# A change to a kernel

A Trainium2 kernel in Tile for eight cores. Each change is traced through the code before it is run; then its result is given, and at the end why.

## The reference

~~~python
import numpy as np
import jax
import jax.numpy as jnp
def _softmax(x, axis=-1):
    return jax.nn.softmax(x, axis=axis)
def _gelu(x):
    return jax.nn.gelu(x, approximate=True)
def _silu(x):
    return jax.nn.silu(x)
def _sigmoid(x):
    return jax.nn.sigmoid(x)
def _layernorm(x, axis=-1, eps=1e-05):
    m = jnp.mean(x, axis=axis, keepdims=True)
    v = jnp.var(x, axis=axis, keepdims=True)
    return (x - m) / jnp.sqrt(v + eps)
def _scatter_add(tgt, idx, src, axis=0):
    return tgt.at[idx].add(src)
def _segment_sum(src, seg, n):
    return jax.ops.segment_sum(src, seg, n)
kernel_name = 'mk_prb_d1_jaxref_r8_678f8f'
def setup_float32(seed: int=0):
    np.random.seed(seed)
    _w = jnp.asarray
    def _L0_attn_setup():
        import jax, jax.numpy as jnp
        import numpy as np
        B, T, H = (4, 512, 256)
        G_EPS = 0.5
        LN_EPS = 1e-05
        INIT_STD = 0.02
        def _g_log(x):
            return jnp.where(x >= 0, jnp.log(jax.nn.relu(x) + G_EPS), -jax.nn.softplus(-x))
        key = jax.random.key(0)
        ks = jax.random.split(key, 4)
        return {'hidden_states': jax.random.normal(ks[0], (B, T, H), jnp.float32), 'W_z': jax.random.normal(ks[1], (H, H), jnp.float32) * INIT_STD, 'b_z': jnp.zeros((H,), jnp.float32), 'W_h': jax.random.normal(ks[2], (H, H), jnp.float32) * INIT_STD, 'b_h': jnp.zeros((H,), jnp.float32), 'ln_w': jnp.ones((H,), jnp.float32), 'ln_b': jnp.zeros((H,), jnp.float32), 'h0': jax.random.normal(ks[3], (H,), jnp.float32) * INIT_STD}
    _L0_attn_in = _L0_attn_setup()
    def _L0_ffn_setup():
        import jax, jax.numpy as jnp
        import numpy as np
        NUM_EXPERTS = 8
        TOP_K = 2
        HIDDEN = 256
        FFN = 704
        BATCH, SEQ = (2, 128)
        key = jax.random.key(0)
        ks = jax.random.split(key, 5)
        scale = 0.02
        hidden_states = jax.random.normal(ks[0], (BATCH, SEQ, HIDDEN), dtype=jnp.float32)
        w_gate = jax.random.normal(ks[1], (NUM_EXPERTS, HIDDEN), dtype=jnp.float32) * scale
        w1 = jax.random.normal(ks[2], (NUM_EXPERTS, FFN, HIDDEN), dtype=jnp.float32) * scale
        w2 = jax.random.normal(ks[3], (NUM_EXPERTS, HIDDEN, FFN), dtype=jnp.float32) * scale
        w3 = jax.random.normal(ks[4], (NUM_EXPERTS, FFN, HIDDEN), dtype=jnp.float32) * scale
        return {'hidden_states': hidden_states, 'w_gate': w_gate, 'w1': w1, 'w2': w2, 'w3': w3}
    _L0_ffn_in = _L0_ffn_setup()
    _d = {'L0_attn_hidden_states': _L0_attn_in['hidden_states'], 'L0_attn_W_z': _L0_attn_in['W_z'], 'L0_attn_b_z': _L0_attn_in['b_z'], 'L0_attn_W_h': _L0_attn_in['W_h'], 'L0_attn_b_h': _L0_attn_in['b_h'], 'L0_attn_ln_w': _L0_attn_in['ln_w'], 'L0_attn_ln_b': _L0_attn_in['ln_b'], 'L0_attn_h0': _L0_attn_in['h0'], 'L0_ffn_w_gate': _L0_ffn_in['w_gate'], 'L0_ffn_w1': _L0_ffn_in['w1'], 'L0_ffn_w2': _L0_ffn_in['w2'], 'L0_ffn_w3': _L0_ffn_in['w3']}
    _x0 = _d['L0_attn_hidden_states']
    _d['L0_attn_hidden_states'] = jax.random.normal(jax.random.fold_in(jax.random.key(0), 1), (2, 1024, 256), dtype=_x0.dtype)
    del _x0
    return _d
def reference_float32(L0_attn_hidden_states, L0_attn_W_z, L0_attn_b_z, L0_attn_W_h, L0_attn_b_h, L0_attn_ln_w, L0_attn_ln_b, L0_attn_h0, L0_ffn_w_gate, L0_ffn_w1, L0_ffn_w2, L0_ffn_w3):
    def _L0_attn_ref(hidden_states, W_z, b_z, W_h, b_h, ln_w, ln_b, h0):
        import jax, jax.numpy as jnp
        import numpy as np
        B, T, H = (4, 512, 256)
        G_EPS = 0.5
        LN_EPS = 1e-05
        INIT_STD = 0.02
        def _g_log(x):
            return jnp.where(x >= 0, jnp.log(jax.nn.relu(x) + G_EPS), -jax.nn.softplus(-x))
        Bc, Tc, Hc = hidden_states.shape
        k = hidden_states @ W_z.T + b_z
        log_z = -jax.nn.softplus(-k)
        log_coeffs = -jax.nn.softplus(k)
        log_tilde_h = _g_log(hidden_states @ W_h.T + b_h)
        log_h0 = jnp.broadcast_to(_g_log(h0), (Bc, 1, Hc))
        log_values = jnp.concatenate([log_h0, log_z + log_tilde_h], axis=1)
        a_star = jnp.pad(jnp.cumsum(log_coeffs, axis=-1), ((0, 0), (1, 0), (0, 0)))
        log_h = a_star + jax.lax.cumlogsumexp(log_values - a_star, axis=1)
        log_h = (log_h - log_h.mean()) / jnp.std(log_h, ddof=1)
        h = jnp.exp(log_h)[:, 1:, :]
        x = h + hidden_states
        mu = x.mean(axis=-1, keepdims=True)
        var = x.var(axis=-1, keepdims=True)
        return (x - mu) * jax.lax.rsqrt(var + LN_EPS) * ln_w + ln_b
    def _L0_ffn_ref(hidden_states, w_gate, w1, w2, w3):
        import jax, jax.numpy as jnp
        import numpy as np
        NUM_EXPERTS = 8
        TOP_K = 2
        HIDDEN = 256
        FFN = 704
        BATCH, SEQ = (2, 128)
        B, S, D = hidden_states.shape
        x = hidden_states.reshape(-1, D)
        router_logits = x @ w_gate.T
        routing_weights = jax.nn.softmax(router_logits.astype(jnp.float32), axis=-1)
        routing_weights, selected_experts = jax.lax.top_k(routing_weights, TOP_K)
        routing_weights = routing_weights / jnp.sum(routing_weights, axis=-1, keepdims=True)
        routing_weights = routing_weights.astype(x.dtype)
        out = jnp.zeros_like(x)
        for e in range(NUM_EXPERTS):
            expert_weight = jnp.sum(routing_weights * (selected_experts == e), axis=-1, keepdims=True)
            h = jax.nn.silu(x @ w1[e].T) * (x @ w3[e].T)
            out = out + h @ w2[e].T * expert_weight
        return out.reshape(B, S, D)
    x = L0_attn_hidden_states
    xn = _layernorm(x, axis=-1)
    x = x + _L0_attn_ref(xn, L0_attn_W_z, L0_attn_b_z, L0_attn_W_h, L0_attn_b_h, L0_attn_ln_w, L0_attn_ln_b, L0_attn_h0) + _L0_ffn_ref(xn, L0_ffn_w_gate, L0_ffn_w1, L0_ffn_w2, L0_ffn_w3)
    return x
_drawn_inputs = setup_float32
def setup_float32(seed=0):
    import zlib
    import numpy as np
    out = dict(_drawn_inputs(seed))
    spreads = {'L0_attn_b_z': (0.0, 1.18),
     'L0_attn_b_h': (0.0, 0.939),
     'L0_attn_ln_w': (1.0, 0.2),
     'L0_attn_ln_b': (0.0, 0.389)}
    factors = {'L0_attn_h0': 64.0,
     'L0_ffn_w_gate': 6.286,
     'L0_ffn_w1': 5.52,
     'L0_ffn_w2': 5.451,
     'L0_ffn_w3': 5.452,
     'L0_attn_W_h': 6.592}
    for name, (base, spread) in spreads.items():
        noise = np.random.default_rng([zlib.crc32(name.encode()), seed]).standard_normal(out[name].shape)
        drawn = base * np.exp(spread * noise) if base else spread * noise
        out[name] = jnp.asarray(drawn.astype(out[name].dtype))
    for name, factor in factors.items():
        out[name] = (out[name] * factor).astype(out[name].dtype)
    return out
def setup_inputs():
    return {k: jnp.asarray(v).astype(jnp.bfloat16) for k, v in setup_float32(0).items()}
def reference(**inputs):
    out = reference_float32(**{k: v.astype(jnp.float32) for k, v in inputs.items()})
    return jax.tree.map(lambda v: v.astype(jnp.bfloat16), out)
~~~

## The kernel

This version passes the check below.

~~~python
import numpy as np
import concourse.bass as bass
from concourse import mybir
from concourse.replica_groups import PhysicalAddress, get_dma_mask_from_physical, logical_to_physical_core_id
from contextlib import ExitStack
G = [list(range(8))]
C = 96
NTOT = 2 * 1025 * 256
UNB = (NTOT / (NTOT - 1)) ** 0.5
BF = mybir.dt.bfloat16
F32 = mybir.dt.float32
F32R = mybir.dt.float32r
U32 = mybir.dt.uint32
A = mybir.AluOpType
AF = mybir.ActivationFunctionType
AX = mybir.AxisListType
ET = mybir.EngineType
ENGS = mybir.ALL_ENGINES
LNEXP = "natural_log_exp_and_others"
SILU = "silu_and_others"
def input_shard_spec():
    return {"L0_attn_hidden_states": (("core_a",), ("core_b", "hbm"), None)}
def kernel(tc, ins, outs):
    nc = tc.nc
    V, S, PE, GP, SY = nc.vector, nc.scalar, nc.tensor, nc.gpsimd, nc.sync
    x = ins["L0_attn_hidden_states"]
    out = outs[0]
    with ExitStack() as ctx:
        wk = ctx.enter_context(tc.sbuf_pool(name="wk", bufs=1))
        gp = ctx.enter_context(tc.sbuf_pool(name="gp", bufs=4))
        gc = ctx.enter_context(tc.sbuf_pool(name="gc", bufs=6))
        ps_l = ctx.enter_context(tc.psum_pool(name="ps_l", bufs=1))
        ps_b = ctx.enter_context(tc.psum_pool(name="ps_b", bufs=7))
        ctx.enter_context(tc.manual_schedule())
        def T(shape, dt, name):
            return wk.tile(shape, dt, name=name)
        def pb(shape, dt=F32):
            return ps_b.tile(shape, dt, name="pb")
        xt = T([128, 2, 256], BF, "xt")
        S.dma_start(out=xt[:], in_=x[0].rearrange("(n p) d -> p n d", p=128))
        S.preload_act_table_set(LNEXP)
        pid = SY.partition_id()
        w1, w2, w3 = ins["L0_ffn_w1"], ins["L0_ffn_w2"], ins["L0_ffn_w3"]
        mine = lambda w: w[bass.ds(pid, 1), :, :].rearrange("a r c -> (a r) c")
        wa = T([128, 2, 2, 704], BF, "wa")
        wb = T([128, 6, 256], BF, "wb")
        SY.dma_start_transpose(out=wa[:, :, 0, :], in_=mine(w3))
        SY.dma_start_transpose(out=wa[:, :, 1, :], in_=mine(w1))
        SY.dma_start_transpose(out=wb[:, 0:5, :], in_=mine(w2)[:, 0:640])
        w2r = T([128, 2, 64], BF, "w2r")
        SY.dma_start(out=w2r[:], in_=mine(w2)[:, 640:704].rearrange("(h p) f -> p h f", p=128))
        wg = T([128, 256], BF, "wg")
        brow = T([128, 2, 256], BF, "brow")
        epsc = T([128, 1], F32, "epsc")
        onesb = T([128, 256], BF, "onesb")
        V.memset(onesb[:], 1.0)
        V.memset(wg[:], 0.0)
        V.memset(brow[:], 0.0)
        V.memset(epsc[:], 1e-5)
        negb = T([128, 256], BF, "negb")
        V.memset(negb[:], -1.0)
        finf = [T([128, 8, 128], F32, f"fin{n}") for n in range(2)]
        fin = [f[:].bitcast(BF) for f in finf]
        V.memset(finf[0][:], 0.0)
        S.dma_start(out=wg[0:8, :], in_=ins["L0_ffn_w_gate"][:, :])
        wz = T([128, 2, 256], BF, "wz")
        wh = T([128, 2, 256], BF, "wh")
        S.dma_start(out=wz[:], in_=ins["L0_attn_W_z"][:, :].rearrange("(h p) d -> p h d", p=128))
        S.dma_start(out=brow[0:1, 0, :], in_=ins["L0_attn_b_z"][:].unsqueeze(0))
        S.dma_start(out=wh[:], in_=ins["L0_attn_W_h"][:, :].rearrange("(h p) d -> p h d", p=128))
        S.dma_start(out=brow[0:1, 1, :], in_=ins["L0_attn_b_h"][:].unsqueeze(0))
        h0 = T([128, 2], BF, "h0")
        SY.dma_start(out=h0[:], in_=ins["L0_attn_h0"][:].rearrange("(h p) -> p h", p=128))
        tab = np.full((8, 9), -1e30, np.float32)
        tab[:, 8] = 0.0
        for r in range(8):
            for q in range(8):
                if q // 4 == r // 4 and q < r:
                    tab[r, q] = 0.0
        table = nc.inline_tensor(tab, name="carry_mask")
        cmask = T([128, 9], F32, "cmask")
        SY.dma_start(out=cmask[:], in_=table[bass.ds(pid, 1), :].to_broadcast([128, 9]))
        lnw = T([128, 256], BF, "lnw")
        lnb = T([128, 256], BF, "lnb")
        SY.dma_start(out=lnw[:], in_=ins["L0_attn_ln_w"][:].unsqueeze(0).to_broadcast([128, 256]))
        SY.dma_start(out=lnb[:], in_=ins["L0_attn_ln_b"][:].unsqueeze(0).to_broadcast([128, 256]))
        onesf = T([128, 256], F32, "onesf")
        onesr = T([128, 128], F32R, "onesr")
        identr = T([128, 128], F32R, "identr")
        onesn = T([128, 128], F32, "onesn")
        ident = T([128, 128], BF, "ident")
        identf = T([128, 128], F32, "identf")
        triSf = T([128, 128], F32R, "triSf")
        triS = T([128, 128], BF, "triS")
        iot = T([128, C, 8], BF, "iot")
        iota8 = T([128, 8], F32, "iota8")
        GP.affine_select(out=ident[:], in_=onesb[:, 0:128], pattern=[[-1, 128]], compare_op=A.is_equal, fill=0.0, base=0, channel_multiplier=1)
        GP.affine_select(out=triS[:], in_=onesb[:, 0:128], pattern=[[1, 128]], compare_op=A.is_gt, fill=0.0, base=0, channel_multiplier=-1)
        GP.iota(out=iota8[:], pattern=[[1, 8]], base=0, channel_multiplier=0, allow_small_or_imprecise_dtypes=True)
        GP.iota(out=iot[:], pattern=[[1, C], [0, 8]], base=1, channel_multiplier=0, allow_small_or_imprecise_dtypes=True)
        GP.memset(onesf[:], 1.0)
        GP.affine_select(out=triSf[:], in_=onesb[:, 0:128], pattern=[[1, 128]], compare_op=A.is_gt, fill=0.0, base=0, channel_multiplier=-1)
        GP.tensor_copy(identf[:], ident[:])
        GP.tensor_copy(identr[:], ident[:])
        GP.tensor_copy(onesr[:], onesb[:, 0:128])
        GP.memset(onesn[:], UNB / NTOT)
        ntri = T([128, 256], F32R, "ntri")
        wsum = T([128, 2], F32, "wsum")
        gt = T([128, 6, 2, 4 * C], BF, "gt")
        mhalf = T([128, 1], F32, "mhalf")
        GP.memset(mhalf[:], -0.5)
        zero = T([128, 256], F32, "zero")
        GP.memset(zero[:], 0.0)
        GP.memset(gt[0:64, 5], 0.0)
        GP.memset(wb[0:64, 5, :], 0.0)
        def warm(k):
            p = pb([128, 256])
            for _ in range(k):
                PE.matmul(p[:], lhsT=onesb[:, 0:128], rhs=onesb[:], start=True, stop=True)
        warm(10)
        st = T([128, 2, 6], F32, "st")
        mv = T([128, 2, 2], F32, "mv")
        for n in range(2):
            V.bn_stats(out=st[:, n, :], in_=xt[:, n, :])
        for n in range(2):
            V.bn_aggr(out=mv[:, n, :], in_=st[:, n, :])
        rstd = T([128, 2], F32, "rstd")
        pxT = pb([128, 2, 256], BF)
        for n in range(2):
            for dk in range(2):
                PE.transpose(pxT[:, dk, n * 128 : (n + 1) * 128], xt[:, n, dk * 128 : (dk + 1) * 128], ident[:])
        xT = T([128, 2, 256], BF, "xT")
        V.tensor_copy(xT[:], pxT[:])
        S.activation(rstd[:], mv[:, :, 1], AF.Ln, bias=epsc[:])
        S.activation(rstd[:], rstd[:], AF.Exp, scale=-0.5)
        pg_ = pb([128, 2, 128], BF)
        for dk in range(2):
            PE.transpose(pg_[:, dk, :], wg[:, dk * 128 : (dk + 1) * 128], ident[:])
        warm(2)
        wgT = T([128, 2, 8], BF, "wgT")
        V.tensor_copy(wgT[:], pg_[:, :, 0:8])
        lg = pb([128, 3, 8])
        for dk in range(2):
            PE.matmul(lg[:, 2, :], lhsT=onesb[:, 0:128], rhs=wgT[:, dk, :], start=dk == 0, stop=dk == 1)
        for n in range(2):
            for dk in range(2):
                PE.matmul(lg[:, n, :], lhsT=xT[:, dk, n * 128 : (n + 1) * 128], rhs=wgT[:, dk, :], start=dk == 0, stop=dk == 1)
        gs = T([128, 8], F32, "gs")
        xn = T([128, 2, 256], BF, "xn")
        for n in range(2):
            V.tensor_scalar(out=xn[:, n, :], in0=xt[:, n, :], scalar1=mv[:, n, 0:1], scalar2=rstd[:, n : n + 1], op0=A.subtract, op1=A.mult)
        V.tensor_copy(gs[:], lg[:, 2, :])
        def transpose4(src, name):
            p = pb([128, 2, 256], BF)
            for h in range(2):
                for dk in range(2):
                    PE.transpose(p[:, dk, h * 128 : (h + 1) * 128], src[:, h, dk * 128 : (dk + 1) * 128], ident[:])
            t = T([128, 2, 256], BF, name)
            S.copy(t[:], p[:])
            return t
        wzT = transpose4(wz, "wzT")
        warm(1)
        kz = pb([128, 2, 256])
        kh = pb([128, 2, 256])
        pxt = pb([128, 2, 256], BF)
        for n in range(2):
            for dk in range(2):
                PE.transpose(pxt[:, dk, n * 128 : (n + 1) * 128], xn[:, n, dk * 128 : (dk + 1) * 128], ident[:])
        xnT = T([128, 2, 256], BF, "xnT")
        S.copy(xnT[:], pxt[:])
        whT = transpose4(wh, "whT")
        lo_ = T([128, 2, 8], F32, "logits")
        t8 = T([128, 2, 8], F32, "t8")
        ix = T([128, 2, 8], U32, "ix")
        ixf = T([128, 2, 2], F32, "ixf")
        m0 = T([128, 2, 8], F32, "m0")
        m1 = T([128, 2, 8], F32, "m1")
        mask = T([128, 2, 8], BF, "mask")
        dl = T([128, 2, 8], F32, "dl")
        for n in range(2):
            V.scalar_tensor_tensor(out=lo_[:, n, :], in0=gs[:], scalar=mv[:, n, 0:1], in1=lg[:, n, :], op0=A.mult, op1=A.subtract, reverse1=True)
        for n in range(2):
            V.max(out=t8[:, n, :], in_=lo_[:, n, :])
        for n in range(2):
            V.max_index(out=ix[:, n, :], in_max=t8[:, n, :], in_values=lo_[:, n, :])
        V.tensor_copy(ixf[:], ix[:, :, 0:2])
        i8b = iota8[:].unsqueeze(1).to_broadcast([128, 2, 8])
        V.tensor_tensor(out=m0[:], in0=i8b, in1=ixf[:, :, 0:1].to_broadcast([128, 2, 8]), op=A.is_equal)
        V.tensor_tensor(out=m1[:], in0=i8b, in1=ixf[:, :, 1:2].to_broadcast([128, 2, 8]), op=A.is_equal)
        V.tensor_tensor(out=mask[:], in0=m0[:], in1=m1[:], op=A.add)
        for n in range(2):
            V.tensor_scalar(out=dl[:, n, :], in0=lo_[:, n, :], scalar1=t8[:, n, 0:1], scalar2=rstd[:, n : n + 1], op0=A.subtract, op1=A.mult)
        ex = T([128, 2, 8], F32, "ex")
        exm = T([128, 2, 8], F32, "exm")
        den = T([128, 2], F32, "den")
        rden = T([128, 2], F32, "rden")
        wt = T([128, 2, 8], BF, "wt")
        def proj(k, wT, i, hs=(0, 1)):
            for h in hs:
                for dk in range(2):
                    PE.matmul(k[:, h, :], lhsT=wT[:, dk, h * 128 : (h + 1) * 128], rhs=xnT[:, dk, :], start=h == 0 and dk == 0, stop=False, skip_group_check=True)
                PE.matmul(k[:, h, :], lhsT=brow[:, i, h * 128 : (h + 1) * 128], rhs=onesb[:], start=False, stop=True, skip_group_check=True)
        proj(kz, wzT, 0)
        pos = pb([128, 3, 8])
        PE.matmul(pos[:, 0, :], lhsT=triS[:], rhs=mask[:, 0, :], start=True, stop=True)
        PE.matmul(pos[:, 1, :], lhsT=onesb[:, 0:128], rhs=mask[:, 0, :], start=True, stop=False)
        PE.matmul(pos[:, 1, :], lhsT=triS[:], rhs=mask[:, 1, :], start=False, stop=True)
        pm = T([128, 2, 8], BF, "pm")
        V.scalar_tensor_tensor(out=pm[:], in0=pos[:, 0:2, :], scalar=1.0, in1=mask[:], op0=A.add, op1=A.mult)
        for n in range(2):
            PE.matmul(pos[:, 2, :], lhsT=onesb[:, 0:128], rhs=mask[:, n, :], start=n == 0, stop=n == 1)
        proj(kh, whT, 1)
        Bx = pb([128, 2, 256])
        proj(Bx, wzT, 0)
        kzf = kz[:].rearrange("p h t -> p (h t)")
        khf = kh[:].rearrange("p h t -> p (h t)")
        P = T([128, 2, C, 8], BF, "P")
        def onehot(n):
            V.tensor_tensor(out=P[:, n, :, :], in0=iot[:], in1=pm[:, n, :].unsqueeze(1).to_broadcast([128, C, 8]), op=A.is_equal)
        onehot(0)
        cmax = T([128, 1], F32, "cmax")
        flag = T([128, 1], mybir.dt.int32, "flag")
        wov = T([128, 8, 2], F32, "wov")
        V.tensor_reduce(out=cmax[:], in_=pos[:, 2, :], axis=AX.X, op=A.max)
        onehot(1)
        wr = T([128, 2, 128], BF, "wr")
        xnf = T([128, 2, 256], F32, "xnf")
        for n in range(2):
            GP.tensor_scalar(out=xnf[:, n, :], in0=xt[:, n, :], scalar1=mv[:, n, 0:1], scalar2=rstd[:, n : n + 1], op0=A.subtract, op1=A.mult)
        for wi in range(2):
            GP.tensor_copy(wr[:, :, wi * 64 : wi * 64 + 64], wa[:, :, wi, 640:704])
        GP.affine_select(out=ntri[:], in_=negb[:], pattern=[[1, 256]], compare_op=A.is_ge, fill=0.0, base=0, channel_multiplier=-1)
        GP.iota(out=wsum[:], pattern=[[128, 2]], base=-256, channel_multiplier=1, allow_small_or_imprecise_dtypes=True)
        GP.memset(finf[1][:], 0.0)
        xres = T([128, 2, 256], F32R, "xres")
        GP.tensor_copy(xres[:], xt[:])
        l = T([128, 512], F32, "l")
        xm = T([128, 512], F32, "xm")
        rl = T([128, 512], F32, "rl")
        l2 = T([128, 512], F32, "l2")
        sp = T([128, 2, 256], F32R, "sp")
        S.activation(l[:], kzf, AF.Abs)
        S.activation(ex[:], dl[:], AF.Exp)
        S.activation(l[:], l[:], AF.Exp, scale=-1.0)
        S.activation(l[:], l[:], AF.Ln, bias=1.0)
        V.tensor_tensor(out=exm[:], in0=ex[:], in1=mask[:], op=A.mult)
        V.tensor_scalar(out=xm[:], in0=khf, scalar1=0.0, scalar2=None, op0=A.min)
        V.tensor_scalar(out=rl[:], in0=khf, scalar1=0.0, scalar2=None, op0=A.max)
        S.activation(l2[:], xm[:], AF.Exp)
        for h in range(2):
            S.activation(rl[:, h * 256 : h * 256 + 256], rl[:, h * 256 : h * 256 + 256], AF.Ln, bias=1.0, scale=2.0)
            S.activation(l2[:, h * 256 : h * 256 + 256], l2[:, h * 256 : h * 256 + 256], AF.Ln, bias=1.0)
        V.tensor_reduce(out=den[:], in_=exm[:], axis=AX.X, op=A.add)
        sums = T([128, 6], F32, "sums")
        for h in range(2):
            V.scalar_tensor_tensor(out=sp[:, h, :], in0=kz[:, h, :], scalar=0.0, in1=l[:, h * 256 : h * 256 + 256], op0=A.max, op1=A.add, accum_out=sums[:, h : h + 1])
        V.reciprocal(rden[:], den[:])
        V.tensor_scalar(out=flag[:], in0=cmax[:], scalar1=C + 0.5, scalar2=None, op0=A.is_gt)
        V.tensor_tensor(out=wt[:], in0=exm[:], in1=rden[:].unsqueeze(2).to_broadcast([128, 2, 8]), op=A.mult)
        xg = T([128, 8, 2, C], BF, "xg")
        rx = T([128, 8, 2, C], BF, "rx")
        pgs = {}
        for n in range(2):
            for c in range(2):
                for dk in range(2):
                    if n == 0:
                        pgs[c, dk] = pb([128, C // 2, 8])
                    PE.matmul(pgs[c, dk][:], lhsT=xn[:, n, dk * 128 : (dk + 1) * 128], rhs=P[:, n, c * (C // 2) : (c + 1) * (C // 2), :], start=n == 0, stop=n == 1)
        PE.matmul(Bx[:, 0, :], lhsT=triSf[:], rhs=sp[:, 0, :], start=False, stop=True, skip_group_check=True)
        PE.matmul(Bx[:, 1, :], lhsT=onesr[:], rhs=sp[:, 0, :], start=False, stop=False, skip_group_check=True)
        PE.matmul(Bx[:, 1, :], lhsT=triSf[:], rhs=sp[:, 1, :], start=False, stop=True, skip_group_check=True)
        for c in range(2):
            for dk in range(2):
                (S.copy if c == 1 else V.tensor_copy)(xg[:, :, dk, c * (C // 2) : (c + 1) * (C // 2)].rearrange("p e s -> p s e"), pgs[c, dk][:])
        gv = T([128, 512], F32, "gv")
        with tc.collective(replica_groups=G, shared_outs=[rx[:]], sems=1) as cc:
            GP.tensor_tensor(out=gv[:, 0:256], in0=rl[:, 0:256], in1=xm[:, 0:256], op=A.add)
            GP.tensor_tensor(out=gv[:, 0:256], in0=gv[:, 0:256], in1=l2[:, 0:256], op=A.subtract)
            GP.tensor_tensor(out=gv[:, 256:512], in0=rl[:, 256:512], in1=xm[:, 256:512], op=A.add)
            i = cc.remote_dma_broadcast_einops(rx[:], xg[:], remote_sem=cc.sems[0], rearrange="R p S k f -> S p R k f")
            cc.wait_inc(cc.sems[0], i, acquire=[rx[:]])
        V.scalar_tensor_tensor(out=wov[:].rearrange("p e n -> p n e"), in0=pm[:], scalar=C + 0.5, in1=wt[:], op0=A.is_gt, op1=A.mult)
        g0 = T([128, 4, 2], F32, "g0")
        V.tensor_scalar(out=g0[:, 0, :], in0=h0[:], scalar1=0.0, scalar2=None, op0=A.min)
        V.tensor_scalar(out=g0[:, 1, :], in0=h0[:], scalar1=0.0, scalar2=None, op0=A.max)
        S.activation(g0[:, 2, :], g0[:, 0, :], AF.Exp)
        S.activation(g0[:, 2, :], g0[:, 2, :], AF.Ln, bias=1.0)
        S.activation(g0[:, 1, :], g0[:, 1, :], AF.Ln, bias=1.0, scale=2.0)
        PT = T([C, 2, 8, 128], BF, "PT")
        Pw = T([128, 2, 8, C], BF, "Pw")
        def weigh(n):
            GP.tensor_tensor(out=Pw[:, n, :, :], in0=P[:, n, :, :].rearrange("p s e -> p e s"), in1=wt[:, n, :].unsqueeze(2).to_broadcast([128, 8, C]), op=A.mult)
        def ptrans(n, eng):
            p = K[(0, 3)[n]][0:C].bitcast(BF).rearrange("p (e t) -> p e t", e=8)
            for e in range(8):
                PE.transpose(p[:, e, :], Pw[:, n, e, :], ident[:])
            eng(PT[:, n, :, :], p)
        pw2 = pb([64, 256], BF)
        for h in range(2):
            PE.transpose(pw2[:, h * 128 : (h + 1) * 128], w2r[:, h, :], ident[:])
        S.copy(wb[64:128, 5, :], pw2[:])
        M = T([128, 2, 257], F32, "M")
        V.memset(M[:, :, 0:1], -1e30)
        dd = T([128, 2, 2, 256], F32, "dd")
        Ss = T([128, 2, 256], F32, "Ss")
        lnS = T([128, 2, 256], F32R, "lnS")
        ag = T([128, 9, 2, 2], F32, "ag")
        le = T([128, 2, 2], F32, "le")
        V.memset(ag[:, 8, :, 1], 1.0)
        GP.tensor_tensor(out=g0[:, 0, :], in0=g0[:, 0, :], in1=g0[:, 2, :], op=A.subtract)
        GP.tensor_tensor(out=g0[:, 0, :], in0=g0[:, 0, :], in1=g0[:, 1, :], op=A.add)
        GP.tensor_copy(ag[:, 8, :, 0], g0[:, 0, :])
        u = T([128, 2, 256], F32, "u")
        V.tensor_tensor(out=u[:, 0, :], in0=Bx[:, 0, :], in1=gv[:, 0:256], op=A.add)
        fn = {k: T([128, 6, 256], BF, f"fn{k}") for k in (1, 3)}
        fn2 = T([128, 2, 704], BF, "fn2")
        fT = T([128, 6, 6, 128], BF, "fT")
        fs = T([128, 2, 256], BF, "fs")
        fg = T([128, 6, 256], BF, "fg")
        fy = T([128, 256], F32, "fy")
        wsh = T([128, 7, 2], F32, "wsh")
        lhT = ps_l.tile([128, 2, 256], F32, name="lhT")
        lhf = lhT[:].rearrange("p n f -> p (n f)")
        pu = lhT
        p = lhf.bitcast(BF)[:, 0:768].rearrange("p (k f) -> p k f", k=6)
        ovf = nc.values_load(flag[0:1, 0:1], engines=ENGS, min_val=0, max_val=1)
        with tc.If(ovf > 0):
            S.preload_act_table_set(SILU)
            with tc.For_i(0, 8, 1) as e:
                for k, w in ((1, w1), (3, w3)):
                    SY.dma_start(out=fn[k][:, 0:5, :], in_=w[bass.ds(e, 1), 0:640, :].rearrange("a (j p) d -> p (a j) d", p=128))
                    SY.dma_start(out=fn[k][0:64, 5, :], in_=w[bass.ds(e, 1), 640:704, :].rearrange("a p d -> p (a d)"))
                SY.dma_start(out=fn2[:], in_=w2[bass.ds(e, 1), :, :].rearrange("a (h p) f -> p (a h) f", p=128))
                for j in range(6):
                    z = 128 if j < 5 else 64
                    f = slice(j * 128, j * 128 + z)
                    for h in range(2):
                        PE.transpose(p[:, h, 0:z], fn[1][0:z, j, h * 128 : (h + 1) * 128], ident[0:z, 0:z])
                        PE.transpose(p[:, 2 + h, 0:z], fn[3][0:z, j, h * 128 : (h + 1) * 128], ident[0:z, 0:z])
                        PE.transpose(p[0:z, 4 + h, :], fn2[:, h, f], ident[:])
                    if j < 5:
                        S.copy(fT[:, j], p)
                    else:
                        S.copy(fT[:, j, 0:4, 0:z], p[:, 0:4, 0:z])
                        S.copy(fT[0:z, j, 4:6, :], p[0:z, 4:6, :])
                    for k in range(2):
                        for dk in range(2):
                            PE.matmul(pu[0:z, k, :], lhsT=fT[:, j, 2 * k + dk, 0:z], rhs=xnT[:, dk, :], start=k == 0 and dk == 0, stop=dk == 1, skip_group_check=True)
                    S.activation(fs[0:z, 0, :], pu[0:z, 0, :], AF.Silu)
                    S.copy(fs[0:z, 1, :], pu[0:z, 1, :])
                    GP.tensor_tensor(out=fg[0:z, j, :], in0=fs[0:z, 0, :], in1=fs[0:z, 1, :], op=A.mult)
                for n in range(2):
                    for j in range(6):
                        z = 128 if j < 5 else 64
                        PE.matmul(pu[:, n, :], lhsT=fg[0:z, j, n * 128 : (n + 1) * 128], rhs=fT[0:z, j, 4:6, :], start=j == 0, stop=j == 5)
                    S.activation(fy[:], pu[:, n, :], AF.Copy, scale=wov[:, 0, n : n + 1])
                    GP.tensor_tensor(out=xres[:, n, :], in0=fy[:], in1=xres[:, n, :], op=A.add)
                GP.tensor_copy(wsh[:], wov[:, 1:8, :])
                GP.tensor_copy(wov[:, 0:7, :], wsh[:])
            S.preload_act_table_set(LNEXP)
        for n in range(2):
            PE.matmul(lhT[:, n, :], lhsT=sp[:, 0, n * 128 : (n + 1) * 128], rhs=ntri[:], start=n == 0, stop=False, skip_group_check=True)
            PE.matmul(lhT[:, n, 128:256], lhsT=sp[:, 1, n * 128 : (n + 1) * 128], rhs=ntri[:, 0:128], start=False, stop=False, skip_group_check=True)
        for h in range(2):
            if h == 1:
                V.tensor_tensor(out=u[:, 1, :], in0=Bx[:, 1, :], in1=gv[:, 256:512], op=A.add)
                V.tensor_tensor(out=u[:, 1, :], in0=u[:, 1, :], in1=l2[:, 256:512], op=A.subtract)
            V.tensor_tensor_scan(out=M[:, h, 1:257], data0=u[:, h, :], data1=u[:, h, :], initial=-1e30, op0=A.max, op1=A.max)
            GP.tensor_tensor(out=dd[:, h, 0, :], in0=M[:, h, 0:256], in1=M[:, h, 1:257], op=A.subtract)
        for h in range(2):
            V.tensor_tensor(out=dd[:, h, 1, :], in0=u[:, h, :], in1=M[:, h, 1:257], op=A.subtract)
        sg = T([128, 9, 2], F32, "sg")
        sq0 = T([128, 2], F32, "sq0")
        ys = T([128, 6, 256], BF, "ys")
        def g1o(g, j, k1, k3=None):
            o = 64 if j == 5 else 0
            p1 = K[k1][o:128, 0 : 4 * C]
            p3 = K[k3][:, 0 : 4 * C] if j < 5 else K[k1][0:64, 0 : 4 * C]
            return p1, p3, o, g, j
        def g1q(g, j, p, k):
            pp = K[k][:, 0 : 4 * C]
            for dk in range(2):
                w = wa[:, dk, 1 - p, j * 128 : (j + 1) * 128] if j < 5 else wr[:, dk, :]
                PE.matmul(pp, lhsT=w, rhs=rx[:, :, dk, 48 * g : 48 * g + 48].rearrange("p r (k s) -> p k r s", s=16), start=dk == 0, stop=dk == 1)
        def g1s(p1, p3, o, g, j):
            s1 = gp.tile([128, 4 * C], BF, name="s1")
            S.activation(s1[o:128], p1, AF.Silu)
            return s1, p3, o, g, j
        def g1m(s1, p3, o, g, j):
            V.tensor_tensor(out=gt[o:128, j, g, :], in0=s1[o:128], in1=p3, op=A.mult)
        def g1v(*a):
            g1m(*g1s(*a))
        def g1d(p1, p3, o, g, j, eng=V.tensor_copy):
            c3 = gc.tile([128, 4 * C], BF, name="c3")
            eng(c3[o:128], p3)
            return p1, c3[o:128], o, g, j
        def g2q(k0, k1):
            return [K[k0][:, 0:256], K[k1][:, 0:256], K[k1][:, 256:512]]
        def g2c(q, g, cs, first=False, last=False):
            for c in cs:
                for t in range(3):
                    PE.matmul(q[t], lhsT=gt[:, c, g, t * 128 : (t + 1) * 128], rhs=wb[:, c, :], start=first and c == cs[0] and t < 2, stop=last and c == cs[-1], skip_group_check=True)
        def alltoall(g):
            with tc.collective(replica_groups=G, shared_outs=[ry[48 * g : 48 * g + 48]], sems=1) as cc:
                i = cc.remote_dma_broadcast_einops(ry[48 * g : 48 * g + 48], ys[:, 3 * g : 3 * g + 3, :], remote_sem=cc.sems[0], rearrange="R (S a) k f -> S (k a) R f")
                cc.wait_inc(cc.sems[0], i, acquire=[ry[48 * g : 48 * g + 48]])
        ry = T([C, 8, 256], BF, "ry")
        K = [pb([128, 512]) for k in range(7)]
        for j in range(3):
            g1q(0, j, 1, j)
        for j in range(3):
            g1q(0, j, 0, 3 + j)
        g1q(0, 5, 0, 6)
        a = {j: g1o(0, j, 3 + j, j) for j in range(3)}
        a[5] = g1o(0, 5, 6)
        a[3], a[4] = g1o(0, 3, 0, 1), g1o(0, 4, 2, 3)
        for j in range(2):
            a[j] = g1d(*a[j], eng=S.copy)
        a[2] = g1d(*a[2])
        g1q(0, 3, 0, 0)
        g1q(0, 3, 1, 1)
        g1q(0, 4, 0, 2)
        for h in range(2):
            S.activation(dd[:, h, :, :], dd[:, h, :, :], AF.Exp)
        S.preload_act_table_set(SILU)
        for h in range(2):
            V.tensor_tensor_scan(out=Ss[:, h, :], data0=dd[:, h, 0, :], data1=dd[:, h, 1, :], initial=0.0, op0=A.mult, op1=A.add)
            if h == 0:
                V.tensor_copy(le[:, :, 0], M[:, :, 256])
        V.tensor_copy(le[:, :, 1], Ss[:, :, 255])
        with tc.collective(replica_groups=G, shared_outs=[ag[:, 0:8]], sems=1) as cc:
            i = cc.remote_dma_broadcast_einops(ag[:, 0:8], le[:], remote_sem=cc.sems[0], repeat="R p h f -> S p R h f")
            cc.wait_inc(cc.sems[0], i, acquire=[ag[:, 0:8]])
        V.tensor_reduce(out=sg[:, 8, 0:1], in_=g0[:, 0, :], axis=AX.X, op=A.add)
        V.tensor_tensor(out=sq0[:], in0=g0[:, 0, :], in1=g0[:, 0, :], op=A.mult)
        V.tensor_reduce(out=sg[:, 8, 1:2], in_=sq0[:], axis=AX.X, op=A.add)
        V.tensor_scalar(out=sg[:, 8, 0:1], in0=sg[:, 8, 0:1], scalar1=2.0, scalar2=None, op0=A.mult)
        V.tensor_scalar(out=sg[:, 8, 1:2], in0=sg[:, 8, 1:2], scalar1=2.0 * UNB, scalar2=None, op0=A.mult)
        V.tensor_tensor(out=sums[:, 0:2], in0=sums[:, 0:2], in1=wsum[:], op=A.mult)
        for j in range(3):
            g1v(*a[j])
        g1q(0, 4, 1, 3)
        cM = T([128, 2, 9], F32, "cM")
        mc = T([128, 2], F32, "mc")
        Sc = T([128, 2], F32, "Sc")
        Mn = T([128, 2, 256], F32R, "Mn")
        ea = T([128, 2, 256], F32, "ea")
        eb = T([128, 2, 256], F32, "eb")
        V.tensor_tensor(out=cM[:], in0=ag[:, :, :, 0].rearrange("p r h -> p h r"), in1=cmask[:].unsqueeze(1).to_broadcast([128, 2, 9]), op=A.add)
        V.tensor_reduce(out=mc[:], in_=cM[:], axis=AX.X, op=A.max)
        V.tensor_tensor(out=cM[:], in0=cM[:], in1=mc[:].unsqueeze(2).to_broadcast([128, 2, 9]), op=A.subtract)
        for h in range(2):
            V.tensor_scalar(out=Mn[:, h, :], in0=M[:, h, 1:257], scalar1=mc[:, h : h + 1], scalar2=None, op0=A.max)
            GP.tensor_tensor(out=ea[:, h, :], in0=M[:, h, 1:257], in1=Mn[:, h, :], op=A.subtract)
        weigh(0)
        for j in (5, 3):
            g1v(*a[j])
        t4 = g1s(*a[4])
        V.tensor_reduce(out=sums[:, 2:3], in_=Mn[:, 0, :], axis=AX.X, op=A.add)
        q = g2q(5, 4)
        g2c(q, 0, (0, 1, 2), first=True)
        g1q(1, 0, 1, 0)
        g1q(1, 0, 0, 2)
        g2c(q, 0, (5, 3))
        S.preload_act_table_set(LNEXP)
        sl = T([128, 2], F32, "sl")
        S.activation(cM[:], cM[:], AF.Exp)
        V.tensor_tensor(out=cM[:], in0=cM[:], in1=ag[:, :, :, 1].rearrange("p r h -> p h r"), op=A.mult)
        V.tensor_reduce(out=Sc[:], in_=cM[:], axis=AX.X, op=A.add)
        for h in range(2):
            S.activation(ea[:, h, :], ea[:, h, :], AF.Exp)
            S.activation(eb[:, h, :], Mn[:, h, :], AF.Exp, scale=-1.0, bias=mc[:, h : h + 1])
            V.tensor_tensor(out=Ss[:, h, :], in0=Ss[:, h, :], in1=ea[:, h, :], op=A.mult)
            if h == 0:
                g1m(*t4)
            V.scalar_tensor_tensor(out=Ss[:, h, :], in0=eb[:, h, :], scalar=Sc[:, h : h + 1], in1=Ss[:, h, :], op0=A.mult, op1=A.add)
        for h in range(2):
            for n in range(2):
                PE.matmul(lhT[:, n, h * 128 : (h + 1) * 128], lhsT=Mn[:, h, n * 128 : (n + 1) * 128], rhs=identr[:], start=False, stop=False, skip_group_check=True)
        g1q(1, 1, 1, 6)
        g1q(1, 1, 0, 1)
        g2c(q, 0, (4,), last=True)
        junk = T([128, 512], F32, "junk")
        V.tensor_reduce(out=sums[:, 3:4], in_=Mn[:, 1, :], axis=AX.X, op=A.add)
        for h in range(2):
            S.activation(lnS[:, h, :], Ss[:, h, :], AF.Ln, accum_out=sums[:, 4 + h : 5 + h])
            for n in range(2):
                PE.matmul(lhT[:, n, h * 128 : (h + 1) * 128], lhsT=lnS[:, h, n * 128 : (n + 1) * 128], rhs=identr[:], start=False, stop=True, skip_group_check=True)
            if h == 0:
                g1q(1, 5, 0, 3)
            if h == 0:
                S.copy(ys[:, 1:3, :], K[4][:].rearrange("p (t d) -> p t d", t=2))
            else:
                S.copy(ys[:, 0, :], q[0])
        g1q(1, 2, 1, 4)
        g1q(1, 2, 0, 5)
        S.activation(junk[:], lhf, AF.Square, scale=UNB**0.5, accum_out=sl[:, 1:2])
        S.preload_act_table_set(SILU)
        b = {0: g1o(1, 0, 2, 0), 1: g1o(1, 1, 1, 6), 5: g1o(1, 5, 3), 2: g1o(1, 2, 5, 4), 3: g1o(1, 3, 0, 6), 4: g1o(1, 4, 4, 6)}
        b[0] = g1d(*b[0])
        V.tensor_reduce(out=sl[:, 0:1], in_=sums[:], axis=AX.X, op=A.add)
        for j in (1, 2):
            b[j] = g1d(*b[j])
        g1q(1, 3, 0, 0)
        g1q(1, 3, 1, 6)
        g1q(1, 4, 0, 4)
        for j in (3, 5):
            b[j] = g1d(*b[j])
        g1q(1, 4, 1, 6)
        b[4] = g1d(*b[4])
        with tc.collective(replica_groups=G, shared_outs=[sg[:, 0:8, :]], sems=1) as cc:
            i = cc.remote_dma_broadcast_einops(sg[:, 0:8, :], sl[:], remote_sem=cc.sems[0], repeat="R p f -> S p R f")
            cc.wait_inc(cc.sems[0], i, acquire=[sg[:, 0:8, :]])
        alltoall(0)
        weigh(1)
        for j in (0, 1, 5, 2):
            g1v(*b[j])
        q = g2q(2, 1)
        g2c(q, 1, (0, 1), first=True)
        pst = K[5][:, 0:18]
        PE.matmul(pst, lhsT=onesn[:], rhs=sg[:].rearrange("p r f -> p (r f)"), start=True, stop=True)
        g2c(q, 1, (5, 2))
        mm = T([128, 2], F32, "mm")
        V.tensor_reduce(out=mm[:], in_=pst.rearrange("p (r f) -> p f r", f=2), axis=AX.X, op=A.add)
        g1v(*b[3])
        vv = T([128, 2], F32, "vv")
        V.scalar_tensor_tensor(out=vv[:, 0:1], in0=mm[:, 0:1], scalar=mm[:, 0:1], in1=mm[:, 1:2], op0=A.mult, op1=A.subtract, reverse1=True)
        GP.tensor_tensor(out=vv[:, 0:1], in0=vv[:, 0:1], in1=mhalf[:], op=A.pow)
        g1v(*b[4])
        V.scalar_tensor_tensor(out=vv[:, 1:2], in0=mm[:, 0:1], scalar=-1.0 / UNB, in1=vv[:, 0:1], op0=A.mult, op1=A.mult)
        S.preload_act_table_set(LNEXP)
        g2c(q, 1, (3, 4), last=True)
        hs = T([128, 2, 256], F32, "hs")
        st2 = T([128, 2, 6], F32, "st2")
        mv2 = T([128, 2, 2], F32, "mv2")
        rs2 = T([128, 2], F32, "rs2")
        S.activation(hs[:, 0, :], lhT[:, 0, :], AF.Exp, bias=vv[:, 1:2], scale=vv[:, 0:1])
        V.tensor_copy(ys[:, 3, :], q[0])
        S.copy(ys[:, 4:6, :], K[1][:].rearrange("p (t d) -> p t d", t=2))
        V.tensor_tensor(out=hs[:, 0, :], in0=hs[:, 0, :], in1=xnf[:, 0, :], op=A.add)
        S.activation(hs[:, 1, :], lhT[:, 1, :], AF.Exp, bias=vv[:, 1:2], scale=vv[:, 0:1])
        ptrans(0, S.copy)
        ptrans(1, S.copy)
        pf = [K[k][:, 0:256] for k in (5, 4)]
        for n in range(2):
            PE.matmul(pf[n], lhsT=identr[:], rhs=xres[:, n, :], start=True, stop=False)
            PE.matmul(pf[n], lhsT=ident[:], rhs=lnb[:], start=False, stop=False)
        alltoall(1)
        V.tensor_tensor(out=hs[:, 1, :], in0=hs[:, 1, :], in1=xnf[:, 1, :], op=A.add)
        def rstd2():
            S.activation(rs2[:], mv2[:, :, 1], AF.Ln, bias=epsc[:])
            S.activation(rs2[:], rs2[:], AF.Exp, scale=-0.5)
        ob = T([128, 2, 256], BF, "ob")
        for n in range(2):
            V.bn_stats(out=st2[:, n, :], in_=hs[:, n, :])
        for n in range(2):
            V.bn_aggr(out=mv2[:, n, :], in_=st2[:, n, :])
        rstd2()
        for n in range(2):
            V.scalar_tensor_tensor(out=hs[:, n, :], in0=hs[:, n, :], scalar=mv2[:, n, 0:1], in1=lnw[:], op0=A.subtract, op1=A.mult)
        for m in range(2):
            for e in range(8):
                PE.matmul(pf[m], lhsT=PT[:, m, e, :], rhs=ry[:, e, :], start=False, stop=e == 7)
        for m in range(2):
            V.scalar_tensor_tensor(out=ob[:, m, :], in0=hs[:, m, :], scalar=rs2[:, m : m + 1], in1=pf[m], op0=A.mult, op1=A.add)
        ov = out[:, :, :].rearrange("b t d -> (b t) d").rearrange("(r n p) d -> p r n d", n=2, p=128)
        with tc.collective(replica_groups=G, shared_outs=fin, sems=2) as cc:
            for arm in tc.SwitchCoreId([ET.Pool]):
                first = arm.logical - arm.logical % 8
                phys = [logical_to_physical_core_id(first + r, arm.node_id_4) for r in range(8)]
                masks = [get_dma_mask_from_physical(p, phys[0]) for p in phys]
                rank = arm.logical % 8
                if rank == 0:
                    cc.wait_entry_barrier(synchronizes=fin)
                    for n in range(2):
                        cc.wait_inc(cc.sems[n], sum(m.bit_count() for m in masks[1:]), acquire=[fin[n]])
                else:
                    pa = PhysicalAddress.from_phys(phys[0], node_id=arm.node_id_4)
                    for n in range(2):
                        cc.remote_dma(fin[n][:, rank, :], ob[:, n, :], remote_sem=cc.sems[n], pid=pa.pnc, routing_id=pa.rid, dma_engine_mask=masks[rank])
        for n in range(2):
            SY.dma_start(out=ov[:, 0, n, :], in_=ob[:, n, :])
        for k in range(4):
            n, w = k // 2, slice((k % 2) * 64, (k % 2) * 64 + 64)
            (S if k % 2 else SY).dma_start(out=ov[w, 1:8, n, :], in_=fin[n][w, 1:8, :])
~~~

## The check

Each version is built for the chip and then run in the instruction-level simulator with its race detector on. The run must end, and the outputs must be finite and agree with the reference within bounds. A version can fail by a data race, a semaphore race, a deadlock, NaN or inf, wrong values, a read of memory that it has not written, or a refusal by the build. The simulator fills memory that was never written with NaN and refuses most reads of bytes that still belong to an earlier tile. Tile gives a tile its slot at its first write; tiles of one tag take their slots in the order in which the code first writes them, while other ready work may be reordered; a deadlock over slots is found when the kernel is built.

## Change 1, to the kernel above

~~~diff
--- before.py
+++ after.py
@@ -490,42 +490,42 @@
                 g1q(1, 5, 0, 3)
             if h == 0:
                 S.copy(ys[:, 1:3, :], K[4][:].rearrange("p (t d) -> p t d", t=2))
+                g1q(1, 2, 1, 4)
             else:
                 S.copy(ys[:, 0, :], q[0])
-        g1q(1, 2, 1, 4)
         g1q(1, 2, 0, 5)
         S.activation(junk[:], lhf, AF.Square, scale=UNB**0.5, accum_out=sl[:, 1:2])
         S.preload_act_table_set(SILU)
         b = {0: g1o(1, 0, 2, 0), 1: g1o(1, 1, 1, 6), 5: g1o(1, 5, 3), 2: g1o(1, 2, 5, 4), 3: g1o(1, 3, 0, 6), 4: g1o(1, 4, 4, 6)}
         b[0] = g1d(*b[0])
         V.tensor_reduce(out=sl[:, 0:1], in_=sums[:], axis=AX.X, op=A.add)
-        for j in (1, 2):
+        for j in (1, 2, 5):
             b[j] = g1d(*b[j])
         g1q(1, 3, 0, 0)
         g1q(1, 3, 1, 6)
+        b[3] = g1d(*b[3])
         g1q(1, 4, 0, 4)
-        for j in (3, 5):
-            b[j] = g1d(*b[j])
         g1q(1, 4, 1, 6)
-        b[4] = g1d(*b[4])
         with tc.collective(replica_groups=G, shared_outs=[sg[:, 0:8, :]], sems=1) as cc:
             i = cc.remote_dma_broadcast_einops(sg[:, 0:8, :], sl[:], remote_sem=cc.sems[0], repeat="R p f -> S p R f")
             cc.wait_inc(cc.sems[0], i, acquire=[sg[:, 0:8, :]])
         alltoall(0)
         weigh(1)
-        for j in (0, 1, 5, 2):
+        q = g2q(2, 1)
+        for j in (0, 1, 5):
             g1v(*b[j])
-        q = g2q(2, 1)
         g2c(q, 1, (0, 1), first=True)
-        pst = K[5][:, 0:18]
+        pst = K[3][:, 0:18]
         PE.matmul(pst, lhsT=onesn[:], rhs=sg[:].rearrange("p r f -> p (r f)"), start=True, stop=True)
-        g2c(q, 1, (5, 2))
+        g2c(q, 1, (5,))
         mm = T([128, 2], F32, "mm")
         V.tensor_reduce(out=mm[:], in_=pst.rearrange("p (r f) -> p f r", f=2), axis=AX.X, op=A.add)
-        g1v(*b[3])
+        g1v(*b[2])
+        g2c(q, 1, (2,))
         vv = T([128, 2], F32, "vv")
         V.scalar_tensor_tensor(out=vv[:, 0:1], in0=mm[:, 0:1], scalar=mm[:, 0:1], in1=mm[:, 1:2], op0=A.mult, op1=A.subtract, reverse1=True)
         GP.tensor_tensor(out=vv[:, 0:1], in0=vv[:, 0:1], in1=mhalf[:], op=A.pow)
+        g1v(*b[3])
         g1v(*b[4])
         V.scalar_tensor_tensor(out=vv[:, 1:2], in0=mm[:, 0:1], scalar=-1.0 / UNB, in1=vv[:, 0:1], op0=A.mult, op1=A.mult)
         S.preload_act_table_set(LNEXP)
@@ -534,11 +534,10 @@
         st2 = T([128, 2, 6], F32, "st2")
         mv2 = T([128, 2, 2], F32, "mv2")
         rs2 = T([128, 2], F32, "rs2")
-        S.activation(hs[:, 0, :], lhT[:, 0, :], AF.Exp, bias=vv[:, 1:2], scale=vv[:, 0:1])
+        for n in range(2):
+            S.activation(hs[:, n, :], lhT[:, n, :], AF.Exp, bias=vv[:, 1:2], scale=vv[:, 0:1])
         V.tensor_copy(ys[:, 3, :], q[0])
-        S.copy(ys[:, 4:6, :], K[1][:].rearrange("p (t d) -> p t d", t=2))
-        V.tensor_tensor(out=hs[:, 0, :], in0=hs[:, 0, :], in1=xnf[:, 0, :], op=A.add)
-        S.activation(hs[:, 1, :], lhT[:, 1, :], AF.Exp, bias=vv[:, 1:2], scale=vv[:, 0:1])
+        V.tensor_copy(ys[:, 4:6, :], K[1][:].rearrange("p (t d) -> p t d", t=2))
         ptrans(0, S.copy)
         ptrans(1, S.copy)
         pf = [K[k][:, 0:256] for k in (5, 4)]
@@ -546,7 +545,8 @@
             PE.matmul(pf[n], lhsT=identr[:], rhs=xres[:, n, :], start=True, stop=False)
             PE.matmul(pf[n], lhsT=ident[:], rhs=lnb[:], start=False, stop=False)
         alltoall(1)
-        V.tensor_tensor(out=hs[:, 1, :], in0=hs[:, 1, :], in1=xnf[:, 1, :], op=A.add)
+        for n in range(2):
+            V.tensor_tensor(out=hs[:, n, :], in0=hs[:, n, :], in1=xnf[:, n, :], op=A.add)
         def rstd2():
             S.activation(rs2[:], mv2[:, :, 1], AF.Ln, bias=epsc[:])
             S.activation(rs2[:], rs2[:], AF.Exp, scale=-0.5)
~~~

### Trace

1. The hunks in order, without judgement:
- `g1q(1, 2, 1, 4)` moves into the `h == 0` arm, after `S.copy(ys[:, 1:3, :], K[4]...)`. It touches K[4] and the PE order around the lhT matmuls.
- `b[5] = g1d` joins the loop over 1 and 2 (K[3], tag `c3`). `b[3] = g1d` moves between `g1q(1, 3, 1, 6)` and `g1q(1, 4, 0, 4)`. `b[4] = g1d` is gone, so its p3 stays in K[6].
- `q = g2q(2, 1)` moves up. `g1v(*b[2])` moves below the `mm` reduction. `pst` moves from K[5] to K[3]. `g2c` is split into `(5,)` and `(2,)`.
- `g1v(*b[3])` moves below the GP `pow`.
- Both `hs` Exp activations become adjacent. The K[1] copy into `ys[:, 4:6, :]` moves from ScalarE to VectorE. Both `hs` adds now follow `alltoall(1)`.

2. Moved K[4] write. Before it, K[4] holds q[1] and q[2], each 256 fp32 columns, finished by `g2c(q, 0, (4,), last=True)`. The `h == 0` arm first reads the full bank with `S.copy(ys[:, 1:3, :], K[4]...)`. Does the new write overtake that read? It stands after it in the same arm on a tracked tile, so PE waits for ScalarE. The other old half, q[0], is K[5]. It is read in the `h == 1` arm, and `g1q(1, 2, 0, 5)` still follows the loop.

3. Can that PE wait form a cycle? PE order is: two lhT matmuls for h=0, `g1q(1,5,0,3)`, the K[4] matmuls, two lhT matmuls for h=1. ScalarE order is: Ln 0, copy of K[4], Ln 1, copy of K[5]. The K[4] copy needs only group 0 matmuls issued before the loop. Ln 1 needs Ss from VectorE, not the new matmuls. No cycle. The new `start=True` clears bits of K[4] only. The PSUM page of the Trainium skill says the clearing covers the bank of the output, and lhT is another bank, so its open accumulation survives.

4. K[3] and the earlier b[5] copy. `g1o(1, 5, 3)` gives p1 = K[3][64:128] and p3 = K[3][0:64]. `g1q(1, 5, 0, 3)` uses `wr`, 128 columns, and writes both halves before the loop ends. The copy then moves p3 to c3[64:128]. Data is present.

5. K[6] by hand:
- `g1q(1,1,1,6)` writes b[1].p3, and `b[1] = g1d` reads it.
- `g1q(1,3,1,6)` writes b[3].p3, and the new `b[3] = g1d` reads it.
- `g1q(1,4,1,6)` writes b[4].p3.

Is b[3].p3 lost to the last write? No: the copy now stands ahead of it. K[0] is rewritten by `g1q(1,3,0,0)` after b[0]'s copy, while b[0].p1 is in K[2]. K[4] is rewritten by `g1q(1,4,0,4)` after b[2]'s copy, while b[2].p1 is in K[5].

6. b[4] without a copy. `g1v(*b[4])` now has in0 = s1 in SBUF, bf16, and in1 = K[6][:, 0:384] in PSUM, fp32, output `gt` in SBUF. The skill's PSUM page allows VectorE one tensor input from PSUM, and this is one. Shapes are [128, 384] throughout and o = 0. Who could write K[6] in between? Later uses are q in K[2] and K[1], pst in K[3], ptrans in K[0] and K[3], pf in K[5] and K[4]. None names K[6], so the value holds.

7. Slots of `c3`, six of them. First writes in order: a0, a1, a2, b0, b1, b2, b5, b3, eight in all. The seventh reuses a0's slot and the eighth a1's. Both were read by `g1v(*a[0])` and `g1v(*a[1])` well before on VectorE. The b5 write therefore waits on nothing later than itself. For `s1`, four slots: a0, a1, a2, a5, a3, a4, b0, b1, b5, b2, b3, b4. b2 is the tenth and takes a5's slot, long released. b3 takes a3's or waits at most for reader a3; b4 waits for a4's reader `g1m(*t4)`. That line precedes all of group 1's multiplies.

Correction to the slot reading: tenth reuses the sixth's slot if slots rotate by four, that is a4's; b3 then reuses b0's and b4 reuses b1's. Readers `g1v(*b[0])` and `g1v(*b[1])` are earlier on VectorE and wait for nothing from b3 or b4. The conclusion stands.

8. `q` and `g2c`. `g2q` only slices, so its move issues nothing. K[2] is read by Silu of b[0] and K[1] by Silu of b[1], both before `g2c(q, 1, (0, 1), first=True)`. In the first c = 0 pass, t=0 starts K[2], t=1 starts K[1] columns 0:256, and t=2 has start False into 256:512, where the t=1 start has just cleared the bits, so it overwrites. Chunks accumulated: 0, 1, then 5, then 2, then 3, 4. Each occurs once, and `last` falls on 4. Each gt chunk is written before its use: 5 by the loop, 2 by `g1v(*b[2])` just above, 3 and 4 above the final call.

9. pst in K[3]. Does it destroy b[5]? p3 was copied in step 4, and p1 is read by Silu in `for j in (0, 1, 5)`, before the pst matmul. `start=True` writes 18 columns on all partitions, so `mm` reads only written values. The next writer is `ptrans(1, ...)`, partitions 0:96 of K[3], after the `mm` reduction. K[5] is no longer pst but still holds b[2].p1; Silu in `g1v(*b[2])` reads it before `pf[0]` starts in K[5]. K[0] (b[3].p1) and K[4] (b[4].p1) are also read before ptrans(0) and pf[1].

10. Waits across engines at the statistics. VectorE's `mm` waits for pst, PE waits for sg from the collective, and that needs sl. sl[:, 0:1] is reduced before the b[1] copy, and sl[:, 1:2] by the Square before the SILU preload. The collective does not wait for anything VectorE does after `mm`. PE before pst needs gt 0 and 1 only, written before `mm`. `g2c(q,1,(2,))` stands after pst, so the late b[2] does not block it. The GP `pow` needs vv, already issued; VectorE issues two multiplies and then the vv[:, 1:2] product, which waits for GP. `weigh(1)` on GP needs P and wt, both old. This chain has no back edge.

11. Tables. Silu for b[2], b[3], b[4] all stand before `S.preload_act_table_set(LNEXP)`. The scalar engine page of the Trainium skill warns that a function absent from the active set gives wrong data silently; no Silu crosses the switch. The two Exp calls follow it.

12. Tail. `V.tensor_copy(ys[:, 4:6, :], K[1]...)` reads PSUM fp32 as [128, 2, 256] and writes bf16 SBUF, legal on VectorE. It precedes `alltoall(1)`, which sends ys[:, 3:6]. The adds on hs follow both Exp writes and precede `bn_stats` for each n. xnf is old. ys[:, 0:3], sent by `alltoall(0)`, is not touched. No collective, semaphore or shared output changed.

13. Weighing. No fault was found. The riskiest new access is the pst matmul in K[3], closed by `g1v(*b[5])` inside the loop above it and the earlier b[5] `g1d`. Next is b[4]'s direct read of K[6], closed by no later writer of that bank. The forecast is that the version passes.

Verdict before the run: it passes the check (chance of passing: 95 in 100).

### Result

The version passed the check.

## Why change 1 passed

A near version gave wrong values:

~~~text
AssertionError: relative error 5.759547e-01 > 2e-2
assert 0.5759546712078599 < 0.02
~~~

From that version to this one:

~~~diff
--- before.py
+++ after.py
@@ -489,7 +489,7 @@
             if h == 0:
                 g1q(1, 5, 0, 3)
-                g1q(1, 2, 1, 4)
             if h == 0:
                 S.copy(ys[:, 1:3, :], K[4][:].rearrange("p (t d) -> p t d", t=2))
+                g1q(1, 2, 1, 4)
             else:
                 S.copy(ys[:, 0, :], q[0])
~~~

The easiest place to break is bank K[4]. After `g2c(q, 0, (4,), last=True)` it holds `q[1]` and `q[2]`, 512 fp32 columns that exist nowhere else until `S.copy(ys[:, 1:3, :], K[4][:]...)` reads them. The moved `g1q(1, 2, 1, 4)` writes columns 0:384 of that bank with `start=dk == 0`. Here it stands after the copy, so the tracked write waits for the read.

The near version differs only in placing that `g1q` above the copy. Tile keeps accesses in the order written, so the copy then waits for the new matmuls and reads their result: all of `ys[:, 1, :]` and the first half of `ys[:, 2, :]` become group 1 products, and `alltoall(0)` sends them. The access is ordered and initialised, so no race or unwritten read arises. The message shows only `relative error 5.759547e-01 > 2e-2`; that it comes from these columns is pinned by the one-line difference. The rule is the program order that Tile preserves, and it comes from the code and Tile's dependency tracking.

Elsewhere, `b[3] = g1d(*b[3])` stands before `g1q(1, 4, 1, 6)` rewrites K[6], and b[5]'s copy and Silu precede the `pst` matmul in K[3].

On a chip. No chip run of this version is shown, and a pass in the simulator leaves that open.

The trace in hindsight. The forecast was right. Step 2 decided it: it asked whether the K[4] write overtakes the copy and closed that with the line order, which the near run confirms. Step 13 ranked `pst` and K[6] above it, though the near run shows K[4] was a live risk.
Step 10 says PE before `pst` "needs gt 0 and 1 only". It also waits for b[3]'s copy before K[6] is rewritten, for the Silus of b[0] and b[1] before K[2] and K[1] are restarted, and for b[5]'s copy and Silu before K[3] is. All stand before `mm`, so no cycle follows.
Step 7 first says b2 "takes a5's slot"; the tenth follows the sixth, a4, as its own correction says. The pass settles the slot and cross-engine waits in the build and the simulator.

To carry over. When a matmul that rewrites columns of a PSUM tile is moved earlier, check that the last evacuation of those columns still stands above it in the code: Tile orders the pair within one tile as written, so a swap can give wrong values and no race.
